# A change to a kernel

A Trainium2 kernel in raw Bass. Each change is traced through the code before it is run; then its result is given, and at the end why.

## The inputs

The reference program's inputs, by name, type and shape:

~~~text
x: float32 [8, 256, 128]
ctx_1024: float32 [8, 256, 128]
mask_BxSxS2_bf1: bool [8, 256, 256]
L0_attn_mem: float32 [64, 128]
L0_attn_wq: float32 [128, 128]
L0_attn_wk: float32 [128, 128]
L0_attn_wv: float32 [128, 128]
L0_attn_wo: float32 [128, 128]
L0_attn_w1: float32 [512, 128]
L0_attn_b1: float32 [512]
L0_attn_w2: float32 [128, 512]
L0_attn_b2: float32 [128]
L0_attn_lin1: float32 [128, 128]
L0_attn_lin2: float32 [128, 128]
L0_attn_alpha: float32 []
L0_attn_theta: float32 []
L0_xattn_wq: float32 [128, 128]
L0_xattn_bq: float32 [128]
L0_xattn_wk: float32 [128, 128]
L0_xattn_bk: float32 [128]
L0_xattn_wv: float32 [128, 128]
L0_xattn_bv: float32 [128]
L0_xattn_wo: float32 [128, 128]
L0_xattn_bo: float32 [128]
L0_ffn_router_w: float32 [8, 128]
L0_ffn_w1: float32 [8, 128, 512]
L0_ffn_w2: float32 [8, 512, 128]
L1_attn_W_Q: float32 [128, 128]
L1_attn_W_K: float32 [128, 128]
L1_attn_W_V: float32 [128, 128]
L1_xattn_igate_w: float32 [8, 384]
L1_xattn_igate_b: float32 [8]
L1_xattn_fgate_w: float32 [8, 384]
L1_xattn_fgate_b: float32 [8]
L1_xattn_out_w: float32 [128]
L1_ffn_gate_w: float32 [8, 128]
L1_ffn_gate_b: float32 [8]
L1_ffn_expert_w: float32 [8, 128, 128]
L1_ffn_expert_b: float32 [8, 128]
~~~

## The kernel

This version passes the check below. Parts that the changes do not touch are left out, as marked.

~~~python
from contextlib import ExitStack
import concourse.bass as bass
from concourse import mybir
F32 = mybir.dt.float32
BF16 = mybir.dt.bfloat16
U8 = mybir.dt.uint8
U32 = mybir.dt.uint32
ALU = mybir.AluOpType
ACT = mybir.ActivationFunctionType
AX = mybir.AxisListType
P = 128
B, S, D = 8, 256, 128
NB = 2
STEPS = B // NB
T = NB * S
NC = T // P
QC = S // P
# ... lines 18 to 23 left out
KB = P + WIN
H1, DH1 = 16, 8
E = 8
CAP = int(1.25 * B * S * 2 / E) + 1
H2, DH2 = 8, 16
EPS = 1e-5
NEG = -float(2 ** 100)
TERMS = [(0, 0), (0, 1), (0, 2), (1, 0), (1, 1), (2, 0)]
class Signal:
    def __init__(self, sem, per=1, primed=0):
        self.sem, self.per, self.primed = sem, per, primed
    def at(self, step, n=None):
        return self.sem, step * self.per + (self.per if n is None else n) + self.primed
    def before(self, step):
        return self.sem, step * self.per + self.primed
    def prime(self, eng):
        eng.sem_inc(self.sem, self.primed)
# ... lines 41 to 46 left out
    def link(self, ins, apart=None):
        self.n += 1
        ins.then_inc(self.links.sem, 1)
        if apart:
            wait_apart(self.eng, apart, *self.links.at(self.step, self.n))
        else:
            self.eng.wait_ge(*self.links.at(self.step, self.n))
    def close(self):
        assert self.n == self.links.per, (self.links.sem, self.n)
def decoder_kernel(nc, a, out, parts_dram):
    with ExitStack() as ctx:
        def sb(name, shape, dt=F32, scope=ctx):
            return scope.enter_context(nc.sbuf_tensor(name, shape, dt))
        def signal(name, per=1, primed=0):
            return Signal(ctx.enter_context(nc.semaphore(name)), per, primed)
        bank = [ctx.enter_context(nc.psum_tensor(f"bank{i}", [P, 512], F32)) for i in range(8)]
# ... lines 63 to 79 left out
        moe_w2 = sb("moe_w2", [P, E, FC, P])
        x_bq = sb("x_bq", [P, 1])
# ... lines 82 to 89 stand in the diff
        ffn_w = sb("ffn_w", [P, E * P])
        ffn_b = sb("ffn_b", [1, E * P])
        ident = sb("ident", [P, P])
# ... lines 93 to 98 left out
        window = sb("window", [P, KB])
        mem_mask = sb("mem_mask", [M, M])
# ... lines 101 to 107 stand in the diff
        passed = signal("passed")
        const_ready = signal("const_ready")
# ... lines 110 to 156 left out
        v_aug = sb("v_aug", [P, NC, H1, 32])
        neg_max = sb("neg_max", [96, S], BF16)
# ... lines 159 to 166 stand in the diff
        x_in_used = signal("x_in_used", primed=1)
        ctx_used = signal("ctx_used", primed=1)
# ... lines 169 to 175 left out
        merged = signal("merged")
        merged_tr = signal("merged_tr")
# ... lines 178 to 184 stand in the diff
        k_b = signal("k_b")
        q_b = signal("q_b")
        v_b = signal("v_b")
        kf_ready = signal("kf_ready")
        kh_ready = signal("kh_ready")
        k_parts_ready = signal("k_parts_ready")
# ... lines 191 to 237 left out
        neg_pm_ready = signal("neg_pm_ready")
        cols_ready = signal("cols_ready")
# ... lines 240 to 245 stand in the diff
        pv2_ready = signal("pv2_ready", NB * 2)
        o5_copied = signal("o5_copied", NB)
        o5_tr = signal("o5_tr")
        var2_ready = signal("var2_ready")
        rstd2_ready = signal("rstd2_ready")
        rep_ready = signal("rep_ready")
        fl_ready = signal("fl_ready")
        fmax_ready = signal("fmax_ready")
# ... lines 254 to 260 stand in the diff
        dve_b = signal("dve_b", 90)
        pool_b = signal("pool_b", 2)
# ... lines 263 to 276 left out
        stage = ExitStack()
# ... lines 278 to 283 left out
        stage = ExitStack()
# ... lines 285 to 291 left out
        scope_b = ExitStack()
        x_in = sb("x_in", [P, NC, P], scope=scope_b)
        xT_in = sb("xT_in", [P, T], scope=scope_b)
        X = sb("X", [P, NC, P], scope=scope_b)
        XT = sb("XT", [P, T], scope=scope_b)
        Y = sb("Y", [P, NC, P], scope=scope_b)
# ... lines 298 to 304 stand in the diff
        mask_q = sb("mask_q", [P, NC, S], U8, scope=scope_b)
        mask_k = sb("mask_k", [P, NC, S], U8, scope=scope_b)
        add_q = sb("add_q", [P, NC, S], scope=scope_b)
        add_k = sb("add_k", [P, NC, S], BF16, scope=scope_b)
        q_parts = sb("q_parts", [P, 3, T], BF16, scope=scope_b)
        k_parts = sb("k_parts", [P, 3, T], BF16, scope=scope_b)
# ... lines 311 to 328 left out
        fgate = sb("fgate", [P, NB, E], scope=scope_b)
        stage = ExitStack()
# ... lines 331 to 341 left out
        stage = ExitStack()
        he = sb("he", [P, 2, FC, T], scope=stage)
        stage.close()
        stage = ExitStack()
# ... lines 346 to 349 left out
        apT = sb("apT", [P, NB, 3 * P], scope=stage)
# ... lines 351 to 372 stand in the diff
        stage = ExitStack()
# ... lines 374 to 376 left out
        scope_b.close()
# ... lines 378 to 383 left out
        def zd_banks(c):
# ... lines 385 to 390 stand in the diff
            (w1T[:], a["L0_attn_w1T"]), (w2[:], a["L0_attn_w2"]),
            (w2T[:], a["L0_attn_w2T"].rearrange("(k p) d -> p k d", p=P)),
            (b1[:], a["L0_attn_b1_cols"]),
            (b2[:], a["L0_attn_b2"].unsqueeze(1)),
# ... lines 395 to 401 left out
        late_w = [
            (router[:], a["L0_ffn_router_wT"]),
            (moe_w1[:], a["L0_ffn_w1"].rearrange("e d f -> d e f")),
            (moe_w2[:], a["L0_ffn_w2"].rearrange("e (k p) d -> p e k d", p=P)),
# ... lines 406 to 421 stand in the diff
        @block.sync
        def _(sp):
            out_saved.prime(sp)
            for dst, src in loads_w:
                sp.dma_start(dst, src).then_inc(load_w.sem, 16)
            with sp.Fori(0, STEPS) as i:
                sp.wait_ge(*zd_ready.before(i))
                sp.dma_start(xin[:, :, M:KW], a["xT"][:, bass.ds(i * T, T)].rearrange("d (b t) -> d b t", b=NB)).then_inc(xin_loaded.sem, 16)
# ... lines 430 to 436 stand in the diff
                sp.dma_start(x_in[:], a["x"].rearrange("b s d -> (b s) d")[rows, :].rearrange("(c p) d -> p c d", p=P)).then_inc(b_x_loaded.sem, 16)
                sp.wait_ge(*ctx_used.before(i))
                sp.dma_start(ctxT[:], a["ctxT"][:, rows]).then_inc(b_ctx_loaded.sem, 16)
                sp.dma_start(ctx_tok[:], a["ctx_1024"].rearrange("b s d -> (b s) d")[rows, :].rearrange("(c p) d -> p c d", p=P)).then_inc(b_ctx_loaded.sem, 16)
                sp.dma_start(mask_q[:], a["mask_BxSxS2_bf1"].rearrange("b q k -> (b q) k")[rows, :].rearrange("(c p) k -> p c k", p=P)).then_inc(b_ctx_loaded.sem, 16)
                sp.dma_start(mask_k[:], a["maskT"].rearrange("b k q -> (b k) q")[rows, :].rearrange("(c p) q -> p c q", p=P)).then_inc(b_ctx_loaded.sem, 16)
# ... lines 443 to 448 stand in the diff
                for s in range(2):
                    for r, (_, part) in enumerate(TERMS):
                        sp.dma_start(k_stack[64 * s + DH1 * r:64 * s + DH1 * (r + 1), :, s, :], of_heads(0, part, s)).then_inc(k_stacked.sem, 16)
                for j in range(3):
                    sp.wait_ge(*q_parts_ready.at(i, j + 1))
                    sp.dma_start(parts_dram[1, j], q_parts[:, j, :]).then_inc(q_saved[j].sem, 16)
                for j in range(3):
                    sp.wait_ge(*q_saved[j].at(i))
# ... lines 457 to 464 stand in the diff
            bias_summed.prime(pool)
            def select(made, tile, op, fill, base, pattern, channel):
                made.link(pool.affine_select(out=tile, in_=tile, compare_op=op, fill=fill, base=base,
                                             pattern=pattern, channel_multiplier=channel))
            made = Chain(pool, zeros_made, 0)
            made.link(pool.memset(kpad[:], 0.0))
            pool.memset(ident[:], 0.0)
# ... lines 472 to 476 left out
            select(made, window[:], ALU.is_ge, NEG, WIN, [[-1, KB]], 1)
# ... lines 478 to 480 left out
            pool.memset(past_b[:], 0.0)
# ... lines 482 to 492 stand in the diff
            pool.memset(v2_aug[:, :, :, DH2:DH2 + 1], float(DH2) ** -0.5)
            select(made, future_b[:], ALU.is_ge, NEG, 0, [[-1, P]], 1)
            select(made, past_b[:], ALU.is_ge, NEG, 0, [[1, P]], -1)
            select(made, before_b[:], ALU.is_gt, 0.0, 0, [[1, P]], -1)
            for part in range(3):
                rows = slice(32 * part, 32 * part + H1)
# ... lines 499 to 503 left out
            with pool.Fori(0, STEPS) as i:
                for c in range(NC + 1):
# ... lines 506 to 511 left out
                    if c == 0:
                        pool.wait_ge(*bias_summed.before(i))
# ... lines 514 to 522 stand in the diff
                pool_chain.link(pool.tensor_copy(k_parts[:, 1, :], kr))
                pool.tensor_tensor(k_parts[:, 2, :], kr, k_parts[:, 1, :], ALU.subtract).then_inc(k_parts_ready.sem, 1)
# ... lines 525 to 543 stand in the diff
            for primed in (grads_ready, zd_ready):
                primed.prime(pe)
# ... lines 546 to 551 left out
            with pe.Fori(0, STEPS) as i:
# ... lines 553 to 563 left out
                def scores(u):
# ... lines 565 to 567 left out
                    for h in range(H0):
                        dst = s_banks(u)[h // 2]
# ... lines 570 to 592 left out
                def outputs(u):
# ... lines 594 to 597 left out
                    for h in range(H0):
# ... lines 599 to 601 left out
                        else:
                            dst = bank[7][r, (b * QC + c) * P:(b * QC + c + 1) * P]
# ... lines 604 to 607 left out
                pe.wait_ge(*grads_added.before(i))
                pe.wait_ge(*bias_summed.before(i))
# ... lines 610 to 633 left out
                pe.transpose(bank[1][0:M, 0:P], eT[:, T:T + M], ident[:]).then_inc(eT_tr.sem, 1)
# ... lines 635 to 654 left out
            pe.wait_ge(*grads_added.before(STEPS))
            pe.wait_ge(*bias_summed.before(STEPS))
# ... lines 657 to 659 left out
            for k in range(FC):
                last = pe.transpose(bank[4][:, k * P:(k + 1) * P], grad2[:, k * P:(k + 1) * P], ident[:])
            last.then_inc(upd_pe.sem, 1)
            pe.wait_ge(*updated.at(0))
            pe.wait_ge(*fb_ready.at(0))
# ... lines 665 to 681 stand in the diff
                for k in range(FC):
# ... lines 683 to 685 left out
                pe.matmul(bank[3][:], w["L0_attn_lin1T"][:], vT_all[:, bass.ds(i * T, T)], start=True, stop=True).then_inc(lin1.sem, 1)
# ... lines 687 to 694 left out
                pe.matmul(bank[0][:], w["L0_xattn_wqT"][:], XT[:], start=True, stop=True).then_inc(q_b.sem, 1)
# ... lines 696 to 714 left out
                def scores_k(b, h):
# ... lines 716 to 720 left out
                    for c in range(QC):
                        dst = k_bank(b, h)[:, c * S:(c + 1) * S]
# ... lines 723 to 777 left out
                def up(n):
# ... lines 779 to 781 left out
                    pe.matmul(bank[4 + n % 4][:], moe_w1[:, e, k * P:(k + 1) * P], XT[:], start=True, stop=True).then_inc(up_ready.sem, 1)
# ... lines 783 to 827 left out
                for b in range(NB):
                    pe.wait_ge(*apT_copied.at(i, b + 1))
                    pe.matmul(bank[3][:, 2 * b * P:(2 * b + 1) * P], apT[:, b, 0:P], av[:, b * QC, :], start=True, stop=True)
                    for j in range(2):
# ... lines 832 to 856 stand in the diff
                    last.then_inc(eu_ready.sem, 1)
                def mixed(n):
                    b, g = n // 2, n % 2
                    pe.wait_ge(*c_ready.at(i, 4 * n + 4))
                    for c, lo, q0, width in ((0, 0, 0, S), (1, S, P, P)):
# ... lines 862 to 870 left out
                mixed(3)
# ... lines 872 to 878 stand in the diff
                last.then_inc(o5_tr.sem, 1)
# ... lines 880 to 884 left out
                for n in range(FU):
                    c, half = n // 2, n % 2
                    if n >= 4:
                        pe.wait_ge(*f_act.at(i, n - 3))
                    pe.matmul(bank[4 + n % 4][:], XT[:, c * P:(c + 1) * P], ffn_w[:, half * 512:(half + 1) * 512], start=True, stop=False)
# ... lines 890 to 895 stand in the diff
            act.wait_ge(*mem_qk.at(0))
            act.copy(qT_mem[:], bank[1][:, 0:M]).then_inc(mem_q_done.sem, 1)
            with act.Fori(0, STEPS) as i:
                act.wait_ge(*qk_ready.at(i))
                act.copy(qT[:], bank[5][:]).then_inc(q_copied.sem, 1)
                for h in range(2, H0):
                    r = slice(DH0 * h, DH0 * h + DH0)
                    act.copy(kpad[r, h, :, M:KW], bank[6][r].rearrange("p (b t) -> p b t", b=NB)).then_inc(k_copied_too.sem, 1)
                act.wait_ge(*v_ready.at(i))
                for b in range(NB):
                    for j, n in enumerate([P, P, M]):
                        act.copy(vtok[0:n, b, j, :], v_banks[b][0:n, j * P:(j + 1) * P]).then_inc(v_copied.sem, 1)
                def exponentials(u):
                    n, keys, s = (M, M, u % 2) if units[u][1] is None else (P, KB, u % 2)
                    act.wait_ge(*max_a.at(i, u + 1))
                    for h in range(H0):
                        last = act.activation(probs[0:n, s, h, 0:keys], probs[0:n, s, h, 0:keys], ACT.Exp,
                                              bias=stats[0:n, s, 4 + h:5 + h], scale=float(DH0) ** -0.5,
# ... lines 914 to 917 left out
                for u, (b, c) in enumerate(units):
# ... lines 919 to 923 left out
                    else:
                        act.copy(probsT_a[:, s], bank[3][:]).then_inc(pTa_copied.sem, 1)
# ... lines 926 to 928 left out
                act.copy(oT[:, 0:T], bank[7][:]).then_inc(oT_copied.sem, 1)
                act.copy(oT[:, T:T + M], bank[1][:, 0:M]).then_inc(oT_copied.sem, 1)
                for k in range(FC):
                    act.wait_ge(*zT_a.at(i, k + 1))
                    act.activation(hT[:, k, 0:T], mlp_banks[k][:], ACT.Silu, bias=b1[:, k:k + 1]).then_inc(hT_a.sem, 1)
                act.wait_ge(*zT_a.at(i))
                for k in range(FC):
                    act.activation(hT[:, k, T:T + M], bank[1][:, M * (k + 1):M * (k + 2)], ACT.Silu, bias=b1[:, k:k + 1]).then_inc(hT_a.sem, 1)
                act.wait_ge(*swa_ready.at(i))
                act.copy(vT_mem[:], bank[2][:, 0:M]).then_inc(vT_copied.sem, 1)
                act.wait_ge(*eT_tr.at(i))
                act.copy(etok[:, 0:NC, :], bank[7][:].rearrange("p (c d) -> p c d", c=NC)).then_inc(etok_copied.sem, 1)
                act.copy(etok[0:M, NC, :], bank[1][0:M, 0:P]).then_inc(etok_copied.sem, 1)
                chain = Chain(act, act_a, i)
                for c in range(NC + 1):
# ... lines 944 to 947 left out
                    chain.link(act.activation(sg[0:n, s], zt[0:n, s], ACT.Tanh, scale=0.5))
# ... lines 949 to 955 stand in the diff
                act.activation(kf[:], bank[1][:], ACT.Identity, bias=x_bk[:, 0:1]).then_inc(kf_ready.sem, 1)
                act.wait_ge(*kf_ready.at(i))
                act.copy(k_parts[:, 0, :], kf[:]).then_inc(kh_ready.sem, 1)
                for k in range(FC):
                    act.wait_ge(*zT_b.at(i, k + 1))
                    act.activation(hT[:, k, 0:T], bank[4 + k][:], ACT.Silu, bias=b1_new[:, k:k + 1]).then_inc(hT_b.sem, 1)
                act.wait_ge(*lin1.at(i))
# ... lines 963 to 968 stand in the diff
                        n = b * H1 + h
# ... lines 970 to 973 left out
                        act.activation(pT[:, g % 2, j], k_bank(b, h)[:].rearrange("p (c q) -> p c q", c=QC), ACT.Exp).then_inc(exp_ready.sem, 1)
                    for half in range(2):
# ... lines 976 to 978 left out
                        act.copy(o_heads[:, 2 * half:2 * half + 2, :], bank[half][:].rearrange("p (g q) -> p g q", g=2)).then_inc(o_copied.sem, 1)
                act.wait_ge(*o_tok_tr.at(i))
                act.copy(o_T[:], bank[0][:]).then_inc(o_T_ready.sem, 1)
                x_copy(2)
                act.wait_ge(*share_diff.at(i))
                act.activation(share[:, 1, :], share[:, 0, :], ACT.Exp).then_inc(share_exp.sem, 1)
# ... lines 985 to 992 left out
                act.copy(aq[:], bank[0][:]).then_inc(aq_ready.sem, 1)
                act.copy(av[:], bank[2][:].rearrange("p (c d) -> p c d", c=NC)).then_inc(aq_ready.sem, 1)
                scale = float(D) ** -0.5
                for b in range(NB):
# ... lines 997 to 999 left out
                    act.activation(ap[:, b, 1:3, :], bank[4 + b][:, P:3 * P].rearrange("p (j k) -> p j k", j=2), ACT.Exp,
                                   bias=ast[:, 1, 2 * b + 1:2 * b + 2], scale=scale,
                                   accum_out=ast[:, 2, 2 * b + 1:2 * b + 2]).then_inc(aexp_ready.sem, 1)
                for b in range(NB):
                    act.wait_ge(*apT_ready.at(i, b + 1))
                    act.copy(apT[:, b, :], bank[6 + b][:, 0:3 * P]).then_inc(apT_copied.sem, 1)
                x_copy(4)
                act.wait_ge(*abs_ready.at(i))
                act.activation(cs[:], gl[:], ACT.Exp, scale=-1.0).then_inc(ef_ready.sem, 1)
# ... lines 1009 to 1027 stand in the diff
                for n in range(FU):
                    act.wait_ge(*f_ready.at(i, n + 1))
# ... lines 1030 to 1035 stand in the diff
                primed.prime(dve)
            for t in (gates_w, dz_sum, e_sum, grad1, grad2):
# ... lines 1038 to 1047 left out
            with dve.Fori(0, STEPS) as i:
# ... lines 1049 to 1053 left out
                def maxima(u):
# ... lines 1055 to 1060 left out
                    for h in range(H0):
                        src = s_banks(u)[h // 2][0:n, (h % 2) * KB:(h % 2) * KB + keys]
# ... lines 1063 to 1066 left out
                def normalise(u):
# ... lines 1068 to 1070 left out
                    dve.tensor_tensor(probs[0:n, s, :, 0:keys], probs[0:n, s, :, 0:keys],
                                      stats[0:n, s, 12:16].unsqueeze(2).to_broadcast([n, H0, keys]), ALU.mult).then_inc(norm_a.sem, 1)
# ... lines 1073 to 1087 left out
                dve.tensor_copy(vT_all[:, bass.ds(i * T, T)], bank[0][:]).then_inc(vT_copied.sem, 1)
# ... lines 1089 to 1128 left out
            dve.wait_ge(late_loaded.sem, 16 * len(late_w))
# ... lines 1130 to 1134 left out
            dve.tensor_tensor(fb_parts[64:65, :], fb_row[:, 0], fb_m[:], ALU.subtract).then_inc(fb_ready.sem, 1)
            with dve.Fori(0, STEPS) as i:
                chain = Chain(dve, dve_b, i)
                def layernorm(n, dst):
                    for c in range(NC):
                        last = dve.bn_stats(bn[:, c, :], R[:, c, :])
# ... lines 1141 to 1152 stand in the diff
                dve.wait_ge(*out_mem.at(i))
                dve.tensor_scalar(memT[:], bank[2][:], b2_new[:, 0:1], None, ALU.add).then_inc(memT_ready.sem, 1)
                dve.wait_ge(*g_ready.at(i, 1))
                dve.scalar_tensor_tensor(g1[:], g1[:], 1.0, vT_all[:, bass.ds(i * T, T)], ALU.add, ALU.mult)
# ... lines 1157 to 1171 left out
                dve.tensor_tensor(q_parts[:, 2, :], qr[:], q_parts[:, 1, :], ALU.subtract).then_inc(q_parts_ready.sem, 1)
                dve.wait_ge(*masks_ready.at(i))
                for b in range(NB):
# ... lines 1175 to 1189 left out
                    dve.tensor_tensor(neg_max[64:64 + H1, :], neg_r[:], neg_m[:], ALU.subtract).then_inc(neg_max_ready.sem, 1)
# ... lines 1191 to 1211 left out
                dve.tensor_tensor(share[:, 0, :], top[:, :, 1], top[:, :, 0], ALU.subtract).then_inc(share_diff.sem, 1)
# ... lines 1213 to 1249 left out
                chain.link(dve.reciprocal(ast[:, 3, :], ast[:, 2, :]))
                dve.wait_ge(*apv_ready.at(i))
                for c in range(NC):
                    last = dve.scalar_tensor_tensor(R[:, c, :], bank[3][:, c * P:(c + 1) * P], ast[:, 3, c:c + 1], X[:, c, :], ALU.mult, ALU.add)
# ... lines 1254 to 1285 stand in the diff
                    src = bank[b][:].rearrange("p (c h j) -> p c h j", c=QC, h=H2)
                    last = dve.tensor_copy(den[:, b * QC:(b + 1) * QC, :], src[:, :, :, DH2])
                chain.link(last)
                chain.link(dve.scalar_tensor_tensor(den[:], den[:], -1.0, den[:], ALU.mult, ALU.max))
                chain.link(dve.tensor_tensor(den[:], den[:], em_col[:], ALU.max))
                chain.link(dve.tensor_scalar(den[:], den[:], 1e-6, None, ALU.add))
                chain.link(dve.reciprocal(den[:], den[:]))
                for b in range(NB):
                    src = bank[b][:].rearrange("p (c h j) -> p c h j", c=QC, h=H2)
# ... lines 1295 to 1298 left out
                hs3 = R[:].rearrange("p c (h d) -> p (c h) d", d=DH2)
                wide = [P, NC * H2, DH2]
                chain.link(dve.tensor_reduce(hm[:, 0, :], h3, AX.X, ALU.add))
# ... lines 1302 to 1310 stand in the diff
                dve.tensor_tensor(R[:], hx, X[:], ALU.add).then_inc(ctx_used.sem, 1)
                dve.wait_ge(*ctx_used.at(i))
                layernorm(5, X)
                dve.wait_ge(*xt_ready.at(i))
                chain.link(dve.tensor_reduce(pooled[:], XT[:].rearrange("p (b t) -> p b t", b=NB), AX.X, ALU.add))
# ... lines 1316 to 1326 left out
                dve.tensor_copy(fl[:], hm[:, 0, 0:NB * E].rearrange("p (b e) -> p b e", b=NB)).then_inc(fmax_ready.sem, 1)
# ... lines 1328 to 1332 left out
                for n in range(FU):
                    c, half = n // 2, n % 2
                    b = c // QC
                    dve.wait_ge(*f_act.at(i, n + 1))
# ... lines 1337 to 1343 left out
                    ins.then_inc(f_added.sem, 1)
                    dve.wait_ge(*f_added.at(i, n + 1))
                dve.wait_ge(*out_saved.before(i))
# ... lines 1347 to 1382 left out
~~~

## The check

Each version is built for the chip and then run in the instruction-level simulator with its race detector on. The run must end, and the outputs must be finite and agree with the reference within bounds. A version can fail by a data race, a semaphore race, a deadlock, NaN or inf, wrong values, a read of memory that it has not written, or a refusal by the build. The simulator fills memory that was never written with NaN and refuses most reads of bytes that still belong to an earlier tile. The race detector takes semaphore waits and drains, with what follows from them, as order. Queue order serves between TensorE's matmuls and transposes, except in the row-tile case below; on another engine it does not order a compute instruction's write after an earlier compute instruction's read, whatever the distance. It also counts as data races, when nothing orders them, two engines on one PSUM bank and 32-partition quadrant, reads included; two matmuls from different row tiles of one tiling mode into one bank and quadrant; and two Pool instructions in which different Q7 cores both read or both write the same 16 partitions, the cores being counted from each operand's start partition. A wait on an engine's compute instruction covers its earlier compute instructions. Most reads of SBUF or PSUM bytes last written under another tensor's name are refused, padding included.

## Change 1, to the kernel above

~~~diff
--- before.py
+++ after.py
@@ -82,8 +82,8 @@
         x_bk = sb("x_bk", [P, 1])
         x_bv_rows = sb("x_bv_rows", [P, P])
         x_bo_rows = sb("x_bo_rows", [P, P])
-        gates_w = sb("gates_w", [P, 3, 40])
-        gates_b = sb("gates_b", [40, 1])
+        gates_w = sb("gates_w", [P, NB, 3, 32 + NB * H2])
+        gates_b = sb("gates_b", [32 + NB * H2, 1])
         out_w_rows = sb("out_w_rows", [P, P])
         ffn_gw = sb("ffn_gw", [P, E])
         ffn_gb_rows = sb("ffn_gb_rows", [P, E])
@@ -101,7 +101,7 @@
         head_sel = sb("head_sel", [96, H1, P], BF16)
         row_sel = sb("row_sel", [96, P], BF16)
         iota_e = sb("iota_e", [P, E])
-        minus_half = sb("minus_half", [P, 32])
+        eps = sb("eps", [P, 1])
         vT_all = sb("vT_all", [P, STEPS * T])
         hT = sb("hT", [P, FC, T + M])
         load_w = signal("load_w", 16)
@@ -159,8 +159,8 @@
         seen = sb("seen", [P, E])
         kpad2 = sb("kpad2", [P, H2, T])
         v2_aug = sb("v2_aug", [P, NC, H2, 32])
-        ones8 = sb("ones8", [8, S])
-        neg_pm = sb("neg_pm", [96, T], BF16)
+        ones16 = sb("ones16", [NB * H2, S])
+        neg_pm = sb("neg_pm", [96, S], BF16)
         fb_parts = sb("fb_parts", [96, E * P], BF16)
         b_x_loaded = signal("b_x_loaded", 32)
         b_ctx_loaded = signal("b_ctx_loaded", 64 + 16 * H2)
@@ -178,7 +178,7 @@
         LN = 6
         var_ready = signal("var_ready", LN)
         rstd_ready = signal("rstd_ready", LN)
-        x_norm = signal("x_norm", LN)
+        x_norm = signal("x_norm", LN * NC)
         x_tr = signal("x_tr", LN - 1)
         xt_ready = signal("xt_ready", LN - 1)
         masks_ready = signal("masks_ready")
@@ -240,6 +240,7 @@
         cols_copied = signal("cols_copied", 2)
         v2_ready = signal("v2_ready")
         MU = NB * H2
+        DEEP = 3
         eu_ready = signal("eu_ready", MU)
         decay_ready = signal("decay_ready", MU)
         c_ready = signal("c_ready", MU)
@@ -254,7 +255,7 @@
         fe_ready = signal("fe_ready")
         FU = NC * 2
         f_ready = signal("f_ready", FU)
-        f_act = signal("f_act", FU)
+        f_act = signal("f_act", FU, primed=1)
         f_added = signal("f_added", FU, primed=1)
         out_saved = signal("out_saved", 16, primed=16)
         fb_ready = signal("fb_ready")
@@ -298,7 +299,7 @@
         R = sb("R", [P, NC, P], scope=scope_b)
         bn = sb("bn", [P, NC, 6], scope=scope_b)
         mv = sb("mv", [P, NC, 2], scope=scope_b)
-        var_eps = sb("var_eps", [P, NC], scope=scope_b)
+        deviation = sb("deviation", [P, NC], scope=scope_b)
         rstd = sb("rstd", [P, NC], scope=scope_b)
         ctxT = sb("ctxT", [P, T], scope=scope_b)
         ctx_tok = sb("ctx_tok", [P, NC, P], scope=scope_b)
@@ -351,22 +352,22 @@
         ast = sb("ast", [P, 4, NC], scope=stage)
         stage.close()
         stage = ExitStack()
-        gi = sb("gi", [8, T], scope=stage)
-        gf = sb("gf", [8, T], scope=stage)
-        gl = sb("gl", [8, T], scope=stage)
-        cs = sb("cs", [8, T], scope=stage)
-        ga = sb("ga", [8, T], scope=stage)
-        pm = sb("pm", [8, T], scope=stage)
-        gm = sb("gm", [8, T], scope=stage)
-        pb2 = sb("pb2", [8, T], BF16, scope=stage)
+        gi = sb("gi", [NB * H2, S], scope=stage)
+        gf = sb("gf", [NB * H2, S], scope=stage)
+        gl = sb("gl", [NB * H2, S], scope=stage)
+        cs = sb("cs", [NB * H2, S], scope=stage)
+        ga = sb("ga", [NB * H2, S], scope=stage)
+        pm = sb("pm", [NB * H2, S], scope=stage)
+        gm = sb("gm", [NB * H2, S], scope=stage)
+        pb2 = sb("pb2", [NB * H2, S], BF16, scope=stage)
         a_col = sb("a_col", [P, NC, H2], scope=stage)
         em_col = sb("em_col", [P, NC, H2], scope=stage)
-        decay = sb("decay", [P, 2, S + P], scope=stage)
+        decay = sb("decay", [P, DEEP, S + P], scope=stage)
         cT = sb("cT", [P, 2, 4, S + P], scope=stage)
         o5 = add_q[:].rearrange("p (b g) s -> p b g s", b=NB)
         den = sb("den", [P, NC, H2], scope=stage)
         hh = o_tok[:].rearrange("p c (h d) -> p c h d", d=DH2)
-        hm = sb("hm", [P, 3, NC * H2], scope=stage)
+        hm = sb("hm", [P, 2, NC * H2], scope=stage)
         hrs = sb("hrs", [P, NC * H2], scope=stage)
         gl_act = cT[:].rearrange("p g j s -> p (g j s)")[:, 0:1024].rearrange("p (n f) -> p n f", n=2)
         stage.close()
@@ -385,6 +386,8 @@
             return ((bank[5], bank[6]), (bank[4], bank[2]), (bank[7], bank[1]))[c % 3]
         def q_bank(b, h):
             return bank[4 + h % 4] if b == 0 else bank[4 + h % 2]
+        def m_banks(n):
+            return ((bank[4], bank[6]), (bank[5], bank[7]), (bank[0], bank[1]))[n % DEEP]
         def k_bank(b, h):
             return bank[6 + h % 2] if b == 0 else bank[4 + h % 4]
         loads_w = [(w[n][:], a[n]) for n in square] + [
@@ -406,16 +409,17 @@
             (x_bq[:], a["L0_xattn_bq"].unsqueeze(1)), (x_bk[:], a["L0_xattn_bk"].unsqueeze(1)),
             (x_bv_rows[:], a["L0_xattn_bv"].partition_broadcast(P)),
             (x_bo_rows[:], a["L0_xattn_bo"].partition_broadcast(P)),
-            (gates_b[0:8, :], a["L1_xattn_igate_b"].unsqueeze(1)),
-            (gates_b[32:40, :], a["L1_xattn_fgate_b"].unsqueeze(1)),
             (out_w_rows[:], a["L1_xattn_out_w"].partition_broadcast(P)),
             (ffn_gw[:], a["L1_ffn_gate_wT"]),
             (ffn_gb_rows[:], a["L1_ffn_gate_b"].partition_broadcast(P)),
             (ffn_w[:], a["L1_ffn_expert_wT"]),
             (ffn_b[:], a["L1_ffn_expert_b"].rearrange("e o -> (e o)").unsqueeze(0)),
-            (gates_w[:, :, 0:8], a["L1_xattn_igate_wT"].rearrange("(j p) e -> p j e", p=P)),
-            (gates_w[:, :, 32:40], a["L1_xattn_fgate_wT"].rearrange("(j p) e -> p j e", p=P)),
         ]
+        for row, gate_name in ((0, "igate"), (32, "fgate")):
+            for b in range(NB):
+                r = slice(row + H2 * b, row + H2 * (b + 1))
+                late_w.append((gates_b[r, :], a[f"L1_xattn_{gate_name}_b"].unsqueeze(1)))
+                late_w.append((gates_w[:, b, :, r], a[f"L1_xattn_{gate_name}_wT"].rearrange("(j p) e -> p j e", p=P)))
         late_loaded = signal("late_loaded")
         def of_heads(n, part, s):
             return parts_dram[n, part].rearrange("(p s d) t -> s d p t", s=2, d=DH1)[s]
@@ -430,7 +434,7 @@
                 sp.wait_ge(*grads_ready.before(i))
                 sp.dma_start(xtok[:, 0:NC, :], a["x"].rearrange("b s d -> (b s) d")[bass.ds(i * T, T), :].rearrange("(c p) d -> p c d", p=P)).then_inc(xtok_loaded.sem, 16)
             sp.wait_ge(*updated.at(0))
-            with sp.Fori(0, STEPS) as i:
+            def load(i):
                 rows = bass.ds(i * T, T)
                 sp.wait_ge(*x_in_used.before(i))
                 sp.dma_start(xT_in[:], a["xT"][:, rows]).then_inc(b_x_loaded.sem, 16)
@@ -443,6 +447,7 @@
                 for h in range(H2):
                     r = slice(DH2 * h, DH2 * h + DH2)
                     sp.dma_start(kpad2[r, h, :], a["ctxT"][r, rows]).then_inc(b_ctx_loaded.sem, 16)
+            def stack(i):
                 sp.wait_ge(*k_parts_ready.at(i))
                 sp.dma_start(parts_dram[0].rearrange("j d t -> d j t"), k_parts[:]).then_inc(k_saved.sem, 16)
                 sp.wait_ge(*k_saved.at(i))
@@ -457,8 +462,16 @@
                     for r in [r for r, term in enumerate(TERMS) if term[0] == j]:
                         for s in range(2):
                             sp.dma_start(q_stack[64 * s + DH1 * r:64 * s + DH1 * (r + 1)], of_heads(1, j, s)).then_inc(q_stacked.sem, 16)
+            def save(i):
                 sp.wait_ge(*x_norm.at(i))
-                sp.dma_start(out.rearrange("b s d -> (b s) d")[rows, :].rearrange("(c p) d -> p c d", p=P), Y[:]).then_inc(out_saved.sem, 16)
+                sp.dma_start(out.rearrange("b s d -> (b s) d")[bass.ds(i * T, T), :].rearrange("(c p) d -> p c d", p=P), Y[:]).then_inc(out_saved.sem, 16)
+            load(0)
+            with sp.Fori(0, STEPS - 1) as i:
+                stack(i)
+                load(i + 1)
+                save(i)
+            stack(STEPS - 1)
+            save(STEPS - 1)
             sp.wait_ge(*out_saved.before(STEPS))
         @block.gpsimd
         def _(pool):
@@ -482,11 +495,11 @@
             pool.memset(before_b[:], 1.0)
             pool.memset(head_sel[:], 0.0)
             pool.memset(row_sel[:], 0.0)
-            pool.memset(minus_half[:], -0.5)
+            pool.memset(eps[:], EPS)
             pool.iota(iota_e[:], pattern=[[1, E]], base=0, channel_multiplier=0, allow_small_or_imprecise_dtypes=True)
             for t in (q_stack, k_stack, neg_max, neg_pm, kpad2, v_aug, v2_aug, seen, fb_parts):
                 pool.memset(t[:], 0.0)
-            pool.memset(ones8[:], 1.0)
+            pool.memset(ones16[:], 1.0)
             made = Chain(pool, masks_made, 0)
             made.link(pool.memset(ones_b[:], 1.0))
             pool.memset(v_aug[:, :, :, DH1:DH1 + 1], 1.0)
@@ -514,9 +527,6 @@
                     pool.tensor_tensor(e_sum[0:n], e_sum[0:n], etok[0:n, c, :], ALU.add)
                     pool.tensor_tensor(dz_sum[0:n], dz_sum[0:n], dz[0:n, s], ALU.add).then_inc(bias_summed.sem, 1)
             with pool.Fori(0, STEPS) as i:
-                def rsqrt(n):
-                    pool.wait_ge(*var_ready.at(i, n))
-                    pool.tensor_tensor(rstd[:], var_eps[:], minus_half[:, 0:NC], ALU.pow).then_inc(rstd_ready.sem, 1)
                 pool.wait_ge(*kh_ready.at(i))
                 pool_chain = Chain(pool, pool_b, i)
                 pool_chain.link(pool.tensor_tensor(kr, kf[:], k_parts[:, 0, :], ALU.subtract), passed)
@@ -525,19 +535,11 @@
                 wait_apart(pool, passed, *b_ctx_loaded.at(i))
                 pool.tensor_scalar(add_q[:], mask_q[:], -1.0, -NEG, ALU.add, ALU.mult)
                 pool.tensor_scalar(add_k[:], mask_k[:], -1.0, -NEG, ALU.add, ALU.mult).then_inc(masks_ready.sem, 1)
-                rsqrt(1)
-                pool.wait_ge(*x_norm.at(i, 1))
+                pool.wait_ge(*x_norm.at(i, NC))
                 pool.tensor_tensor(R[:], X[:], x_bo_rows[:].unsqueeze(1).to_broadcast([P, NC, P]), ALU.add).then_inc(x_plus.sem, 1)
-                rsqrt(2)
-                pool.wait_ge(*x_norm.at(i, 2))
+                pool.wait_ge(*x_norm.at(i, 2 * NC))
                 pool.tensor_tensor(R[:], X[:], X[:], ALU.add).then_inc(x_twice.sem, 1)
-                rsqrt(3)
-                rsqrt(4)
                 pool.tensor_scalar(v2_aug[:, :, :, 0:DH2], ctx_tok[:].rearrange("p c (h d) -> p c h d", h=H2), float(DH2) ** -0.5, None, ALU.mult).then_inc(v2_ready.sem, 1)
-                pool.wait_ge(*var2_ready.at(i))
-                pool.tensor_tensor(hrs[:], hm[:, 2, :], minus_half[:, 0:NC * H2], ALU.pow).then_inc(rstd2_ready.sem, 1)
-                rsqrt(5)
-                rsqrt(6)
                 pool_chain.close()
         @block.tensor
         def _(pe):
@@ -665,17 +667,17 @@
             pe.wait_ge(late_loaded.sem, 16 * len(late_w))
             with pe.Fori(0, STEPS) as i:
                 def x_transpose(n):
-                    pe.wait_ge(*x_norm.at(i, n))
                     for c in range(NC):
+                        pe.wait_ge(*x_norm.at(i, (n - 1) * NC + c + 1))
                         last = pe.transpose(bank[7][:, c * P:(c + 1) * P], X[:, c, :], ident[:])
                     last.then_inc(x_tr.sem, 1)
                     pe.wait_ge(*xt_ready.at(i, n))
-                pe.wait_ge(*f_added.before(i))
                 pe.wait_ge(*b_ctx_loaded.at(i))
                 pe.matmul(bank[1][:], w["L0_xattn_wkT"][:], ctxT[:], start=True, stop=True).then_inc(k_b.sem, 1)
                 for c in range(NC):
                     last = pe.matmul(bank[0][:, c * P:(c + 1) * P], ctxT[:, c * P:(c + 1) * P], w["L0_xattn_wvT"][:], start=True, stop=True)
                 last.then_inc(v_b.sem, 1)
+                pe.wait_ge(*f_act.before(i))
                 pe.wait_ge(*b_x_loaded.at(i))
                 for k in range(FC):
                     pe.matmul(bank[4 + k][:], w1T_new[:, k * P:(k + 1) * P], xT_in[:], start=True, stop=True).then_inc(zT_b.sem, 1)
@@ -832,25 +834,34 @@
                         last = pe.matmul(bank[3][:, (2 * b + 1) * P:(2 * b + 2) * P], apT[:, b, (1 + j) * P:(2 + j) * P],
                                          av[:, b * QC + j, :], start=(j == 0), stop=(j == 1))
                 last.then_inc(apv_ready.sem, 1)
+                def gate_products(j):
+                    for b in range(NB):
+                        last = pe.matmul(bank[0][0:32 + NB * H2, 0:S], gates_w[:, b, j, :], (XT if j == 0 else ctxT)[:, b * S:(b + 1) * S],
+                                         start=(j == 1 and b == 0), stop=(j == 0 and b == NB - 1))
+                    return last
+                gate_products(1)
+                gate_products(2)
                 x_transpose(4)
-                for j, src in enumerate([XT, ctxT, ctxT]):
-                    last = pe.matmul(bank[0][0:40, :], gates_w[:, j, :], src[:], start=(j == 0), stop=(j == 2))
+                last = gate_products(0)
                 last.then_inc(pre_ready.sem, 1)
                 wait_apart(pe, passed, *pm_ready.at(i))
-                for c in range(NC):
-                    pe.transpose(bank[1][:, c * H2:(c + 1) * H2], ga[:, c * P:(c + 1) * P], ident[0:H2, 0:H2])
-                for c in range(NC):
-                    last = pe.transpose(bank[1][:, 32 + c * H2:32 + (c + 1) * H2], gm[:, c * P:(c + 1) * P], ident[0:H2, 0:H2])
+                GR = NB * H2
+                for c in range(QC):
+                    pe.transpose(bank[1][:, c * GR:(c + 1) * GR], ga[:, c * P:(c + 1) * P], ident[0:GR, 0:GR])
+                for c in range(QC):
+                    last = pe.transpose(bank[1][:, (QC + c) * GR:(QC + c + 1) * GR], gm[:, c * P:(c + 1) * P], ident[0:GR, 0:GR])
                 last.then_inc(cols_ready.sem, 1)
                 pe.wait_ge(*neg_pm_ready.at(i))
                 pe.wait_ge(*v2_ready.at(i))
                 def exponents(n):
                     b, h = n // H2, n % H2
-                    if n >= 2:
-                        pe.wait_ge(*c_ready.at(i, n - 1))
-                    eb, qb = bank[4 + n % 2], bank[6 + n % 2]
+                    if n >= DEEP:
+                        pe.wait_ge(*c_ready.at(i, n - DEEP + 1))
+                    if n == DEEP - 1:
+                        pe.wait_ge(*cols_copied.at(i))
+                    eb, qb = m_banks(n)
                     for lo, q0, width, c in ((0, b * S, S, 0), (S, b * S + P, P, 1)):
-                        pe.matmul(eb[:, lo:lo + width], head_sel[:, h, :], neg_pm[:, q0:q0 + width], start=True, stop=False)
+                        pe.matmul(eb[:, lo:lo + width], head_sel[:, b * H2 + h, :], neg_pm[:, q0 - b * S:q0 - b * S + width], start=True, stop=False)
                         pe.matmul(eb[:, lo:lo + P], ident_b[:], past_b[:], start=False, stop=True)
                         last = pe.matmul(qb[:, lo:lo + width], kpad2[:, h, b * S + c * P:b * S + (c + 1) * P],
                                          XT[:, q0:q0 + width], start=True, stop=True)
@@ -872,7 +883,7 @@
                 for b in range(NB):
                     pe.wait_ge(*o5_copied.at(i, b + 1))
                     if b == 0:
-                        pe.wait_ge(*cols_copied.at(i))
+                        pe.wait_ge(*c_ready.at(i))
                     for c in range(QC):
                         for g in range(2):
                             last = pe.transpose(bank[b][:, (c * 2 + g) * P:(c * 2 + g + 1) * P], o5[:, b, g, c * P:(c + 1) * P], ident[:])
@@ -890,6 +901,7 @@
                     pe.matmul(bank[4 + n % 4][:], row_sel[:], fb_parts[:, half * 512:(half + 1) * 512], start=False, stop=True).then_inc(f_ready.sem, 1)
         @block.scalar
         def _(act):
+            f_act.prime(act)
             act.wait_ge(*sums_zero.at(0))
             for dst, src in late_w:
                 act.dma_start(dst, src).then_inc(late_loaded.sem, 16)
@@ -949,7 +961,11 @@
                     act.activation(sg[0:n, s], sg[0:n, s], ACT.Copy, scale=0.5, bias=0.5).then_inc(sg_ready.sem, 1)
                 chain.close()
             with act.Fori(0, STEPS) as i:
+                def root(n):
+                    act.wait_ge(*var_ready.at(i, n))
+                    act.activation(deviation[:], mv[:, :, 1], ACT.Sqrt, bias=eps[:, 0:1]).then_inc(rstd_ready.sem, 1)
                 def x_copy(n):
+                    root(n)
                     act.wait_ge(*x_tr.at(i, n))
                     act.copy(XT[:], bank[7][:]).then_inc(xt_ready.sem, 1)
                 act.wait_ge(*k_b.at(i))
@@ -963,6 +979,7 @@
                 act.activation(g1[:], bank[3][:], ACT.Tanh, scale=0.5).then_inc(g_ready.sem, 1)
                 act.wait_ge(*lin_ready.at(i))
                 act.activation(g2[:], bank[4][:], ACT.Tanh, scale=0.5).then_inc(g_ready.sem, 1)
+                act.wait_ge(*k_parts_ready.at(i))
                 x_copy(1)
                 for b in range(NB):
                     for h in range(H1):
@@ -1009,19 +1026,23 @@
                 act.wait_ge(*ef_ready.at(i))
                 act.activation(gl[:], cs[:], ACT.Ln, bias=1.0).then_inc(ln_ready.sem, 1)
                 act.wait_ge(*cols_ready.at(i))
-                act.copy(a_col[:], bank[1][:, 0:32].rearrange("p (c h) -> p c h", c=NC)).then_inc(cols_copied.sem, 1)
-                act.activation(em_col[:], bank[1][:, 32:64].rearrange("p (c h) -> p c h", c=NC), ACT.Exp, scale=-1.0).then_inc(cols_copied.sem, 1)
+                cols = bank[1][:, 0:2 * NC * H2].rearrange("p (n c b h) -> p n c b h", n=2, c=QC, b=NB)
+                act.copy(a_col[:].rearrange("p (b c) h -> p c b h", b=NB), cols[:, 0]).then_inc(cols_copied.sem, 1)
+                act.activation(em_col[:].rearrange("p (b c) h -> p c b h", b=NB), cols[:, 1], ACT.Exp, scale=-1.0).then_inc(cols_copied.sem, 1)
                 act.wait_ge(*cols_copied.at(i, 1))
                 for n in range(MU):
                     b, h = n // H2, n % H2
                     act.wait_ge(*eu_ready.at(i, n + 1))
-                    if n >= 2:
-                        act.wait_ge(*c_ready.at(i, n - 1))
-                    act.activation(decay[:, n % 2, 0:S], bank[4 + n % 2][:, 0:S], ACT.Exp, bias=a_col[:, b * QC, h:h + 1])
-                    act.activation(decay[:, n % 2, S:S + P], bank[4 + n % 2][:, S:S + P], ACT.Exp, bias=a_col[:, b * QC + 1, h:h + 1]).then_inc(decay_ready.sem, 1)
+                    if n >= DEEP:
+                        act.wait_ge(*c_ready.at(i, n - DEEP + 1))
+                    eb = m_banks(n)[0]
+                    act.activation(decay[:, n % DEEP, 0:S], eb[:, 0:S], ACT.Exp, bias=a_col[:, b * QC, h:h + 1])
+                    act.activation(decay[:, n % DEEP, S:S + P], eb[:, S:S + P], ACT.Exp, bias=a_col[:, b * QC + 1, h:h + 1]).then_inc(decay_ready.sem, 1)
                 for b in range(NB):
                     act.wait_ge(*pv2_ready.at(i, 2 * b + 2))
                     act.copy(o5[:, b], bank[2 + b][:].rearrange("p (g q) -> p g q", g=2)).then_inc(o5_copied.sem, 1)
+                act.wait_ge(*var2_ready.at(i))
+                act.activation(hrs[:], hm[:, 0, :], ACT.Sqrt, bias=eps[:, 0:1], scale=1.0 / DH2).then_inc(rstd2_ready.sem, 1)
                 x_copy(5)
                 act.wait_ge(*fmax_ready.at(i))
                 act.activation(fe[:], fl[:], ACT.Exp).then_inc(fe_ready.sem, 1)
@@ -1030,6 +1051,7 @@
                     if n >= 2:
                         act.wait_ge(*f_added.at(i, n - 1))
                     act.activation(gl_act[:, n % 2], bank[4 + n % 4][:], ACT.Gelu).then_inc(f_act.sem, 1)
+                root(6)
         @block.vector
         def _(dve):
             for primed in (grads_added, f_added, x_in_used, ctx_used):
@@ -1141,12 +1163,11 @@
                     chain.link(last, passed)
                     for c in range(NC):
                         last = dve.bn_aggr(mv[:, c, :], bn[:, c, :])
-                    chain.link(last)
-                    dve.tensor_scalar(var_eps[:], mv[:, :, 1], EPS, None, ALU.add).then_inc(var_ready.sem, 1)
+                    last.then_inc(var_ready.sem, 1)
                     dve.wait_ge(*rstd_ready.at(i, n))
+                    chain.link(dve.reciprocal(rstd[:], deviation[:]))
                     for c in range(NC):
-                        last = dve.tensor_scalar(dst[:, c, :], R[:, c, :], mv[:, c, 0:1], rstd[:, c:c + 1], ALU.subtract, ALU.mult)
-                    last.then_inc(x_norm.sem, 1)
+                        dve.tensor_scalar(dst[:, c, :], R[:, c, :], mv[:, c, 0:1], rstd[:, c:c + 1], ALU.subtract, ALU.mult).then_inc(x_norm.sem, 1)
                 dve.wait_ge(*v_b.at(i))
                 dve.tensor_tensor(v_aug[:, :, :, 0:DH1], bank[0][:].rearrange("p (c h d) -> p c h d", c=NC, h=H1),
                                   x_bv_rows[:].rearrange("p (h d) -> p h d", h=H1).unsqueeze(1).to_broadcast([P, NC, H1, DH1]), ALU.add).then_inc(v_aug_ready.sem, 1)
@@ -1254,32 +1275,27 @@
                 chain.link(last)
                 layernorm(4, X)
                 dve.wait_ge(*pre_ready.at(i))
-                dve.tensor_scalar(gi[:], bank[0][0:8, :], gates_b[0:8, 0:1], None, ALU.add)
-                chain.link(dve.tensor_scalar(gf[:], bank[0][32:40, :], gates_b[32:40, 0:1], None, ALU.add))
+                GR = NB * H2
+                dve.tensor_scalar(gi[:], bank[0][0:GR, 0:S], gates_b[0:GR, 0:1], None, ALU.add)
+                chain.link(dve.tensor_scalar(gf[:], bank[0][32:32 + GR, 0:S], gates_b[32:32 + GR, 0:1], None, ALU.add))
                 dve.scalar_tensor_tensor(gl[:], gf[:], -1.0, gf[:], ALU.mult, ALU.max).then_inc(abs_ready.sem, 1)
                 dve.wait_ge(*ln_ready.at(i))
                 chain.link(dve.scalar_tensor_tensor(gf[:], gf[:], 0.0, gl[:], ALU.min, ALU.subtract))
-                for b in range(NB):
-                    q = slice(b * S, (b + 1) * S)
-                    last = dve.tensor_tensor_scan(cs[:, q], ones8[:], gf[:, q], 0.0, ALU.mult, ALU.add)
-                chain.link(last)
+                chain.link(dve.tensor_tensor_scan(cs[:], ones16[:], gf[:], 0.0, ALU.mult, ALU.add))
                 chain.link(dve.tensor_tensor(ga[:], gi[:], cs[:], ALU.subtract))
-                for b in range(NB):
-                    q = slice(b * S, (b + 1) * S)
-                    last = dve.tensor_tensor_scan(pm[:, q], ones8[:], ga[:, q], NEG, ALU.mult, ALU.max)
-                chain.link(last)
+                chain.link(dve.tensor_tensor_scan(pm[:], ones16[:], ga[:], NEG, ALU.mult, ALU.max))
                 dve.tensor_tensor(gm[:], cs[:], pm[:], ALU.add).then_inc(pm_ready.sem, 1)
-                chain.link(dve.tensor_scalar(neg_pm[0:8, :], pm[:], -1.0, None, ALU.mult))
-                chain.link(dve.scalar_tensor_tensor(gi[:], pm[:], -1.0, neg_pm[0:8, :], ALU.mult, ALU.subtract))
+                chain.link(dve.tensor_scalar(neg_pm[0:GR, :], pm[:], -1.0, None, ALU.mult))
+                chain.link(dve.scalar_tensor_tensor(gi[:], pm[:], -1.0, neg_pm[0:GR, :], ALU.mult, ALU.subtract))
                 chain.link(dve.tensor_copy(pb2[:], gi[:]))
-                dve.tensor_copy(neg_pm[32:40, :], pb2[:])
-                dve.tensor_tensor(neg_pm[64:72, :], gi[:], pb2[:], ALU.subtract).then_inc(neg_pm_ready.sem, 1)
+                dve.tensor_copy(neg_pm[32:32 + GR, :], pb2[:])
+                dve.tensor_tensor(neg_pm[64:64 + GR, :], gi[:], pb2[:], ALU.subtract).then_inc(neg_pm_ready.sem, 1)
                 for n in range(MU):
                     b, g, j = n // H2, (n // 4) % 2, n % 4
                     dve.wait_ge(*decay_ready.at(i, n + 1))
                     if n >= 8 and n % 4 == 0:
                         dve.wait_ge(*pv2_ready.at(i, n // 4 - 1))
-                    dve.tensor_tensor(cT[:, g, j, :], bank[6 + n % 2][:, 0:S + P], decay[:, n % 2, :], ALU.mult).then_inc(c_ready.sem, 1)
+                    dve.tensor_tensor(cT[:, g, j, :], m_banks(n)[1][:, 0:S + P], decay[:, n % DEEP, :], ALU.mult).then_inc(c_ready.sem, 1)
                 dve.wait_ge(*o5_tr.at(i))
                 dve.wait_ge(*cols_copied.at(i))
                 for b in range(NB):
@@ -1302,9 +1318,9 @@
                 chain.link(dve.tensor_scalar(hm[:, 1, :], hm[:, 0, :], 1.0 / DH2, None, ALU.mult))
                 chain.link(dve.tensor_tensor(h3, h3, hm[:, 1, :].unsqueeze(2).to_broadcast(wide), ALU.subtract))
                 chain.link(dve.tensor_tensor(hs3, h3, h3, ALU.mult))
-                chain.link(dve.tensor_reduce(hm[:, 0, :], hs3, AX.X, ALU.add))
-                dve.tensor_scalar(hm[:, 2, :], hm[:, 0, :], 1.0 / DH2, EPS, ALU.mult, ALU.add).then_inc(var2_ready.sem, 1)
+                dve.tensor_reduce(hm[:, 0, :], hs3, AX.X, ALU.add).then_inc(var2_ready.sem, 1)
                 dve.wait_ge(*rstd2_ready.at(i))
+                chain.link(dve.reciprocal(hrs[:], hrs[:]))
                 chain.link(dve.tensor_tensor(h3, h3, hrs[:].unsqueeze(2).to_broadcast(wide), ALU.mult))
                 hx = hh.rearrange("p c h d -> p c (h d)")
                 chain.link(dve.tensor_tensor(hx, hx, out_w_rows[:].unsqueeze(1).to_broadcast([P, NC, P]), ALU.mult))
~~~

### Trace

1. Hunks in order.
 - `gates_w` becomes [P,2,3,48], `gates_b` [48,1]; `minus_half` gives way to `eps`; `ones8` becomes `ones16` [16,256]; `neg_pm` halves to [96,256].
 - `x_norm` counts 24 per step. `DEEP = 3`. `f_act` is primed by 1. `var_eps` becomes `deviation`.
 - Gate tiles become [16,256], `decay` has 3 slots, `hm` has 2 rows, and `m_banks` gives (4,6), (5,7), (0,1).
 - `late_w` gets eight gate DMAs. Sync splits into `load`, `stack`, `save`, with `load(i + 1)` before `save(i)`.
 - Pool loses every `rsqrt`. PE gets chunked `x_transpose`, `f_act.before(i)`, split gate products, 16-row transposes and three-deep exponents.
 - Act gets `root(n)`, a `k_parts_ready` wait and new column copies. DVE gets reciprocals, one scan instead of two, and `m_banks`.

2. Declared counts. Each `layernorm` formerly linked `bn_stats` and `bn_aggr`; it now links `bn_stats` and `reciprocal(rstd[:], deviation[:])`: two either way. The scans give two links before and after. The `hm` reduction loses one and `reciprocal(hrs[:], hrs[:])` adds one. `dve_b` stays at 90, and Pool's two links are untouched. `x_norm` rises by NC = 4 for each of LN = 6 calls, so 24 matches.

3. Gate weights. Product b uses 48 columns, with real weights only in 8b..8b+7 and 32+8b..32+8b+7. Who writes the rest? The loop over `(gates_w, dz_sum, ...)` precedes act's `sums_zero` wait, and the DMAs follow that wait. The memset statement itself is left out; the name `sums_zero` is consistent with it. `gates_b` rows 16 to 31 stay unwritten, but the reads are `[0:GR]` and `[32:32 + GR]`. `late_loaded` waits use `len(late_w)`, which follows the extra entries.

4. Gate accumulation. Six matmuls go to `bank[0][0:48, 0:256]`; only j=1, b=0 has start and only j=0, b=1 has stop. The intervening `x_transpose(4)` writes bank 7, so it clears no bits of bank 0. The Trainium skill's PSUM page puts the clearing at bank × written quadrants: here quadrants 0 and 1, both covered by every product. The zero weights make row group b collect only batch b. Act's earlier read of bank 0, `act.copy(aq[:], bank[0][:])`, precedes the `av` copy and the `apT` copies on act, and PE waits for `apT_copied`. That closes the reuse.

5. Columns and selectors. Transposes write c·16 for `ga` and 32+c·16 for `gm`. The view `(n c b h)` reads n·32+c·16+b·8+h, the same layout, and `"p (b c) h -> p c b h"` stores it at b·QC+c, which the bias `b * QC` reads. `head_sel` has H1 = 16 heads; index b·8+h reaches 15. `neg_pm` slices are 0:256 and 128:256, inside S. Output starts 0, 32 and 64 are quadrant starts. `ones16` is memset on the same Pool list as `ones8` was.

6. Three-deep units. n=0 takes banks 4/6, n=1 5/7, n=2 0/1. Can n=2 overwrite the columns in bank 1? `if n == DEEP - 1` waits for both column copies. Gate values in bank 0 were read before `pm_ready`. n=3 waits `c_ready.at(i, 1)`, unit 0 finished; n=15 waits for 13 units, covering unit 12. Act uses the same count before rewriting a `decay` slot. DVE reads `m_banks(n)[1]` and act `[0]`, so they never share a bank for a unit. After unit 15, the o5 transposes write banks 0 and 1; `c_ready.at(i)` waits for all 16 units, including unit 14 there. No cycle: act's column copies need only `cols_ready`, which is issued before the exponents.

7. Layernorm ordering. `bn_aggr` increments `var_ready`, act writes `deviation`, DVE waits `rstd_ready`. Does the new DVE write of `rstd` race with the previous layernorm's reads? The next `chain.link(last, passed)` on `bn_stats` waits for a later DVE instruction, covering those reads. Act's rewrite of `deviation` follows `var_ready` of a later DVE instruction than the reciprocal. `mv` is not rewritten before `rstd_ready`. `eps` was set by Pool before its step loop, and act's `k_parts_ready` wait precedes `root(1)`.

8. Arithmetic. Sqrt takes var + EPS, and for `hrs` hm/16 + EPS; both are followed by a reciprocal. The Trainium skill's ScalarE page warns of a loose sqrt budget (65536 ULP) and gives 58 ULP measured over [1,2); an error of that measured size would be small. `hm[:, 2]` has no printed reader left.

9. Act order. `root(5)` stands after `rstd2_ready`, and `root(6)` after all gelus; DVE reaches layernorm 6 after using them. `root(1)` needs `k_parts_ready`, which Pool makes from `kh_ready`, earlier on act. Nothing circular.

10. Pool without `rsqrt`. The definition of `kr` is left out. The new act wait puts Pool's `kr` reads before `XT` is written. Pool's next `kr` write follows `kh_ready(i+1)`, hence act's `root(6)` of step i and PE's FFN matmuls before `k_b`. Had it shared `XT`, those readers are finished. `v2_aug` is rewritten after `x_norm.at(i, 2 * NC)`, behind DVE's `o5_tr` wait of the previous step, so the old PV matmuls are done. Its read of `ctx_tok` reaches `ctx_used` through `v2_ready`, PE and DVE.

11. Early load. At i=0, sync runs `stack(0)`, `load(1)`, `save(0)`; a middle trip is the same, and step 3 is peeled. `load(1)` waits `ctx_used` at 2, set after h and the residual. That follows the gate reads of `ctxT`, the `kpad2` matmuls and Pool's mask reads. `save(0)` waits `x_norm` at 24. DVE's `out_saved.before(1)` is 32, which `save(0)` supplies. No deadlock.

12. What did PE lose with `f_added.before(i)`? The next `k_b` and `v_b` write banks 1 and 0 while the FFN tail runs. DVE's denominator reads of them precede `ctx_used`, and the loads carry that to PE. The router logits' bank is left out, but their read precedes `fmax_ready`, act's gelus follow that, and PE's n=4 waits for the first gelu. Banks 4 to 7 wait `f_act.before(i)`: 1 at i=0 (the prime), 9 at i=1, 25 at i=3. DVE's last `gl_act` reads precede `var_ready` 6 and so act's next `kf` write. The prime also shifts `at(i, n - 3)` consistently.

13. Chunked transposes. PE waits (n-1)·4+c+1: 1..4 for n=1, 17..20 for n=5. Pool waits 4 and 8 before overwriting `R`, when every read is done. The output DMA waits all 24.

14. Forecast: no fault follows from the printed lines. The riskiest new access is the next step's `bank[0]`/`bank[1]` matmul during the FFN tail, closed by `ctx_used` through `b_ctx_loaded.at(i)` and by the gelu waits after `fmax_ready`. The remaining doubt is in aliases and `x_norm` users left out.

Verdict before the run: it passes the check (chance of passing: 81 in 100).

### Result

The version passed the check.

## Why change 1 passed

A near version failed with a data race:

~~~text
RaceCondition: Single-core race (core 0)
WRITE(XT) without proper synchronization with prior op READ(XT) which is Pool instruction #85, but this WRITE is only synchronized with Pool instructions through #84.
Prior Instruction I-348 :  PL TensorTensor wait:S[kh_ready]>=R[Pool_tmp_345] out=[dt.float32@o_tok_set:[[512, 128], [1, 512]]] in=[dt.float32@XT_set:[[512, 128], [1, 512]], dt.bfloat16@k_parts_set:[[1536, 128], [1, 512]]] op=AluOpType.subtract  update:S[pool_b]++1
Current Instruction I-1982 : ACT TensorCopy wait:S[x_tr]>=R[Activation_tmp_1979] out=[dt.float32@XT_set:[[512, 128], [1, 512]]] in=[dt.float32@bank7_set:[[512, 128], [1, 512]]]  update:S[xt_ready]++1
~~~

From that version to this one (the hunks that bear on the fault; 5 others are left out):

~~~diff
--- before.py
+++ after.py
@@ -971,4 +980,5 @@
                 act.wait_ge(*lin_ready.at(i))
                 act.activation(g2[:], bank[4][:], ACT.Tanh, scale=0.5).then_inc(g_ready.sem, 1)
+                act.wait_ge(*k_parts_ready.at(i))
                 x_copy(1)
                 for b in range(NB):
~~~

The fragile place is Pool's first residual, `pool.tensor_tensor(kr, kf[:], k_parts[:, 0, :], ALU.subtract)`. The message shows its input as `XT_set` and its output as `o_tok_set`, so `kf` lies in XT and `kr` in o_tok. Act's `act.copy(XT[:], bank[7][:])` in `x_copy(1)` overwrites those bytes.

In the kernel before the change, Pool's `rsqrt(1)` followed the subtraction. Its `rstd_ready` increment carried the read through DVE's `x_norm` and PE's `x_tr` to act. Change 1 moves the root to act and removes that path. A wait on `x_tr` then says nothing of Pool's instruction #85, which is what the near run reports: the write is ordered only through #84.

The passing version adds `act.wait_ge(*k_parts_ready.at(i))` before `x_copy(1)`. `k_parts_ready` is incremented by Pool's third compute instruction of the step, after the reported read, and by the check's rule a wait on an engine's compute instruction covers its earlier compute instructions. The deciding rule is the check's: a write needs a wait that covers another engine's earlier read. The race on a chip was not run.

The trace in hindsight. The forecast was right. Step 10 decided it: it credits "The new act wait" with putting Pool's reads before the write of `XT`. Step 10 ties that to `kr`, whose definition is left out, and treats sharing with `XT` only as a supposition; the message gives `kf` as the alias of XT and `kr` as o_tok. It also never names the removed `rsqrt(1)` as the old protection, and step 14 ranks the next step's bank 0 and 1 matmuls as riskiest. The pass settles in the simulator the doubts over the memset of `gates_w` in step 3, the router bank in step 12, and the unseen aliases and `x_norm` users in step 14.

To carry over. When work moves off an engine, list what its removed increments also ordered, such as that engine's earlier reads of buffers later overwritten under another name, and find the wait that now covers each read.
